# A change to a kernel

A Trainium2 kernel in raw Bass. Each change is traced through the code before it is run; then its result is given, and at the end why.

## The inputs

From the reference program:

~~~python
kernel_name = 'mk_gnn_ffn_d2_gnn_r8_006e86'
~~~

The reference program's inputs, by name, type and shape:

~~~text
x: float32 [1250, 512]
src: int32 [21250]
dst: int32 [21250]
edge_attr_128: float32 [21250, 128]
L0_gnn_Wk: float32 [512, 256]
L0_gnn_bk: float32 [256]
L0_gnn_Wq: float32 [512, 256]
L0_gnn_bq: float32 [256]
L0_gnn_Wv: float32 [512, 256]
L0_gnn_bv: float32 [256]
L0_gnn_Wa: float32 [256, 512]
L0_gnn_ba: float32 [512]
L0_gnn_Wf: float32 [512, 512]
L0_gnn_bf: float32 [512]
L0_ffn_router_w: float32 [64, 512]
L0_ffn_bias: float32 [64]
L0_ffn_shared_w_gate: float32 [2, 256, 512]
L0_ffn_shared_w_up: float32 [2, 256, 512]
L0_ffn_shared_w_down: float32 [2, 512, 256]
L0_ffn_w_gate: float32 [64, 256, 512]
L0_ffn_w_up: float32 [64, 256, 512]
L0_ffn_w_down: float32 [64, 512, 256]
L1_gnn_W1: float32 [512, 640]
L1_gnn_b1: float32 [512]
L1_gnn_W2: float32 [512, 512]
L1_gnn_b2: float32 [512]
L1_gnn_W_ih: float32 [1536, 512]
L1_gnn_W_hh: float32 [1536, 512]
L1_gnn_b_ih: float32 [1536]
L1_gnn_b_hh: float32 [1536]
L1_gnn_gamma: float32 [512]
L1_gnn_beta: float32 [512]
L1_gnn_run_mean: float32 [512]
L1_gnn_run_var: float32 [512]
L1_ffn_grid: float32 [12]
L1_ffn_w1_base: float32 [256, 512]
L1_ffn_w1_spline: float32 [256, 512, 8]
L1_ffn_w2_base: float32 [512, 256]
L1_ffn_w2_spline: float32 [512, 256, 8]
~~~

## The kernel

This version passes the check below. Parts that the changes do not touch are left out, as marked.

~~~python
from contextlib import ExitStack
import concourse.bass as bass
from concourse import mybir
ALU = mybir.AluOpType
ACT = mybir.ActivationFunctionType
AX_X = mybir.AxisListType.X
F32 = mybir.dt.float32
F32R = mybir.dt.float32r
F16 = mybir.dt.float16
I32 = mybir.dt.int32
U32 = mybir.dt.uint32
RMAX = bass.bass_isa.ReduceOp.max
P = 128
N = 1250
D = 512
KD = D // P
NB = 10
B = N // NB
E = 21250
T = E // B
TU = 4
U = -(-T // TU)
W = 125
ED = 128
H, DH = 8, 32
HV = H * DH
NE, TOPK = 64, 6
CAP = int(N * TOPK * 2.0 / NE)
CH = CAP // 2
# ... lines 30 to 35 left out
SPANS = [(0, 512), (512, 512), (1024, N - 1024)]
# ... lines 37 to 46 left out
class Core:
    def __init__(self, nc, ctx):
        self.nc, self.sems, self.loads = nc, [], []
        sb = lambda name, shape, dt: ctx.enter_context(nc.sbuf_tensor(name, shape, dt))
        self.xT = sb("xT", [P, KD, N], F32)
        self.nT = sb("nT", [P, KD, N], F32)
# ... lines 53 to 63 left out
        self.one = sb("one", [P, 1], F32)
# ... lines 65 to 68 left out
        self.ps = ctx.enter_context(nc.psum_tensor("ps", [P, 8, 512], F32))
        self.psf = self.ps[:, :, :].rearrange("p b c -> p (b c)")
    def sem(self, name):
        self.sems.append(self.nc.alloc_semaphore(name=name))
        return self.sems[-1]
# ... lines 74 to 77 left out
    def ahead(self, stack, name, shape, source):
        buf = stack.enter_context(self.nc.sbuf_tensor(name, shape, F32))
        self.loads.append((buf, source, self.sem(name + "_in")))
        return buf, self.loads[-1][2]
    def p(self, name, i=None, rows=P):
        a, b = COL[name]
        return self.par[0:rows, a:b] if i is None else self.par[0:rows, a + i:a + i + 1]
# ... lines 85 to 89 left out
def unit_windows(c, eng, u):
    base = eng.value_load(c.utab[0:1, u:u + 1], min_val=0, max_val=N - 1)
    count = eng.value_load(c.utab[0:1, U + u:U + u + 1], min_val=1, max_val=NB)
    before = eng.value_load(c.utab[0:1, 2 * U + u:2 * U + u + 1], min_val=0, max_val=U * NB)
# ... lines 94 to 96 left out
def setup(c, d):
    nc = c.nc
    s_idx, s_x, s_const, s_fill, s_pad = (c.sem("su_" + n) for n in ("idx", "x", "const", "fill", "pad"))
    with nc.Block() as block:
        @block.sync
        def _(sp):
            sp.dma_start(c.xT[:, :, :], d["xT"]).then_inc(s_x, 16)
            sp.dma_start(c.par[:, :], d["par"]).then_inc(s_x, 16)
            sp.dma_start(c.dstI[:, :], d["dst"]).then_inc(s_idx, 16)
            sp.wait_ge(s_pad, 1)
            sp.dma_start(c.srcI[:, 0:T], d["src"]).then_inc(s_idx, 16)
            sp.wait_ge(s_idx, 32)
            sp.wait_ge(s_x, 32)
        @block.gpsimd
        def _(pool):
            pool.memset(c.srcI[:, :], 0).then_inc(s_pad, 1)
            pool.memset(c.ident[:, :], 0.0).then_inc(s_fill, 1)
            pool.memset(c.zero16[:, :], 0.0)
            pool.memset(c.meanw[:, :], 1.0 / D)
            pool.memset(c.eps[:, :], 1e-5)
            pool.memset(c.one[:, :], 1.0)
            pool.iota(c.iota16[:, :], pattern=[[1, N + W + 1]], base=0, channel_multiplier=0,
                      allow_small_or_imprecise_dtypes=True)
            pool.wait_ge(s_fill, 1)
            pool.affine_select(out=c.ident[:, :], in_=c.ident[:, :], compare_op=ALU.not_equal, fill=1.0,
                               base=0, pattern=[[-1, P]], channel_multiplier=1).then_inc(s_const, 1)
            pool.wait_ge(s_const, 1)
def unit_ranges(c, ctx):
    sb = lambda name, shape, dt: ctx.enter_context(c.nc.sbuf_tensor(name, shape, dt))
    both = sb("both", [P, 2, U * TU], F32)
# ... lines 127 to 141 left out
    s_both, s_most, s_step, s_iota = (c.sem("ur_" + n) for n in ("both", "most", "step", "iota"))
# ... lines 143 to 149 left out
    def dve_part(dve):
        done = [0]
        def then(ins):
            done[0] += 1
            ins.then_inc(s_step, 1)
# ... lines 155 to 163 left out
        dve.tensor_scalar(both[0:B, 1, 0:T], c.dstF[:, 0:T], -1.0, None, ALU.mult).then_inc(s_both, 1)
# ... lines 165 to 190 left out
        then(dve.tensor_scalar(ublo[:, :], low, -1.0, None, ALU.mult))
# ... lines 192 to 194 left out
        then(dve.tensor_reduce(ucnt[:, :], c1[:, :, :].rearrange("p b u -> p u b"), AX_X, ALU.add))
        then(dve.memset(uone[:, :], 1.0))
        then(dve.tensor_tensor_scan(upre[:, :], uone[:, :], ucnt[:, :], 0.0, ALU.mult, ALU.add))
# ... lines 198 to 202 left out
def layernorm(c, name):
    nc = c.nc
    with ExitStack() as ctx:
        sq = ctx.enter_context(nc.sbuf_tensor(name + "sq", [P, KD, N], F32))
        rstd = ctx.enter_context(nc.sbuf_tensor(name + "rstd", [P, N], F32))
        s_mean, s_cent, s_sq, s_var, s_std, s_rstd = (
            c.sem(name + n) for n in ("mean", "cent", "sq", "var", "std", "rstd"))
        mean, var = c.psf[:, 0:N], c.psf[:, 1536:1536 + N]
        all_k = lambda t, w: t.rearrange("p (o n) -> p o n", o=1).broadcast_to([P, KD, w])
        loads, c.loads = c.loads, []
        with nc.Block() as block:
            @block.sync
            def _(sp):
                for buf, source, s in loads:
                    sp.dma_start(buf[(slice(None),) * len(buf.shape)], source).then_inc(s, 16)
            @block.tensor
            def _(pe):
                for a, w in SPANS:
                    for k in range(KD):
                        mm = pe.matmul(mean[:, a:a + w], c.meanw[:, :], c.xT[:, k, a:a + w],
                                       start=(k == 0), stop=(k == KD - 1))
                    mm.then_inc(s_mean, 1)
                for i, (a, w) in enumerate(SPANS):
                    pe.wait_ge(s_sq, i + 1)
                    for k in range(KD):
                        mm = pe.matmul(var[:, a:a + w], c.meanw[:, :], sq[:, k, a:a + w],
                                       start=(k == 0), stop=(k == KD - 1))
                    mm.then_inc(s_var, 1)
            @block.vector
            def _(dve):
                for i, (a, w) in enumerate(SPANS):
                    dve.wait_ge(s_mean, i + 1)
                    dve.tensor_tensor(c.nT[:, :, a:a + w], c.xT[:, :, a:a + w], all_k(mean[:, a:a + w], w),
                                      ALU.subtract).then_inc(s_cent, 1)
                for i, (a, w) in enumerate(SPANS):
                    dve.wait_ge(s_std, i + 1)
                    dve.reciprocal(rstd[:, a:a + w], rstd[:, a:a + w]).then_inc(s_rstd, 1)
                    dve.wait_ge(s_rstd, i + 1)
                    dve.tensor_tensor(c.nT[:, :, a:a + w], c.nT[:, :, a:a + w], all_k(rstd[:, a:a + w], w), ALU.mult)
            @block.scalar
            def _(act):
                for i, (a, w) in enumerate(SPANS):
                    act.wait_ge(s_cent, i + 1)
                    act.activation(sq[:, :, a:a + w], c.nT[:, :, a:a + w], ACT.Square).then_inc(s_sq, 1)
                for i, (a, w) in enumerate(SPANS):
                    act.wait_ge(s_var, i + 1)
                    act.activation(rstd[:, a:a + w], var[:, a:a + w], ACT.Sqrt, bias=c.eps[:, 0:1])\
                        .then_inc(s_std, 1)
def linear(c, pe, weight, source, m, kt, bank):
    at = bank * 512
    for a, w in SPANS:
        for k in range(kt):
            mm = pe.matmul(c.psf[:, at + a:at + a + w], weight(k, m), source(k)[:, a:a + w],
                           start=(k == 0), stop=(k == kt - 1))
    return mm
def tile_sum(c, bank, rows=P):
    return c.psf[0:rows, bank * 512:bank * 512 + N]
def attention(c, d):
    nc = c.nc
    with ExitStack() as ctx:
        sb = lambda name, shape, dt: ctx.enter_context(nc.sbuf_tensor(name, shape, dt))
        aggT = sb("aggT", [P, 2, N], F32)
# ... lines 265 to 271 stand in the diff
        s_qk, s_hi, s_lo, s_v, s_ve, s_st = (
# ... lines 273 to 278 stand in the diff
            block = cx.enter_context(nc.Block())
# ... lines 280 to 285 stand in the diff
                    for part, (t, s) in enumerate(((hi, s_hi), (lo, s_lo))):
                        sp.wait_ge(s, j + 1)
                        sp.dma_start(d["qk"][j // 2, part, j % 2 * P:j % 2 * P + P, :], t[:, j, :].bitcast(F32))\
                            .then_inc(s_st, 16)
                sp.wait_ge(s_st, 16 * 8)
            @block.tensor
            def _(pe):
                pe.wait_ge(s_wqkv, 16)
                for j in range(4):
                    if j >= 2:
                        pe.wait_ge(s_lo, j - 1)
                    linear(c, pe, lambda k, m: wqkv[:, m // 2, k, m % 2 * P:m % 2 * P + P],
                           lambda k: c.nT[:, k, :], j, KD, j % 2 * 3).then_inc(s_qk, 1)
                for b in range(NB):
                    if b >= 2:
                        pe.wait_ge(s_ve, b - 1)
                    for k in range(KD):
                        mm = pe.matmul(c.ps[0:B, 6 + b % 2, 0:HV], c.nT[:, k, b * B:b * B + B],
                                       wqkv[:, 2, k, :], start=(k == 0), stop=(k == KD - 1))
                    mm.then_inc(s_v, 1)
            @block.scalar
            def _(act):
                for j in range(4):
                    act.wait_ge(s_qk, j + 1)
                    act.activation(hi[:, j, :], tile_sum(c, j % 2 * 3), ACT.Identity,
                                   bias=c.p("bq" if j < 2 else "bk", j % 2)).then_inc(s_hi, 1)
            @block.vector
            def _(dve):
                dve_ranges(dve)
                for j in range(4):
                    dve.wait_ge(s_hi, j + 1)
                    dve.scalar_tensor_tensor(lo[:, j, :], tile_sum(c, j % 2 * 3), c.p("bq" if j < 2 else "bk", j % 2),
# ... lines 318 to 325 stand in the diff
        dst1 = hot.enter_context(nc.sbuf_tensor("dst1", [B, TU, B], F16))
# ... lines 327 to 332 stand in the diff
                for b in range(NB):
                    lo, hi, off = block_range(c, dve, b)
                    with dve.Fori(lo, hi) as u:
                        for h in range(TU // 2):
                            dve.wait_ge(s_free, (u + off) * 2 + h + 1)
                            for q in (2 * h, 2 * h + 1):
                                dve.tensor_scalar(dst1[:, q, :], c.iota16[:, b * B:b * B + B],
                                                  c.dstF[:, bass.ds(u * TU + q, 1)], None, ALU.is_equal)
                                ins = dve.tensor_scalar(src1[:, q, :], c.iota16[:, 0:N],
                                                        c.srcF[:, bass.ds(u * TU + q, 1)], None, ALU.is_equal)
                            ins.then_inc(s_hot, 1)
            @block.tensor
            def _(pe):
                pe.sem_inc(s_free, 2 + 2 * U)
                for b in range(NB):
                    lo, hi, off = block_range(c, pe, b)
                    at = b % 2 * 1536
                    if b >= 2:
                        pe.wait_ge(s_out, b - 1)
                    for a, w in SPANS:
                        pe.matmul(c.psf[0:B, at + a:at + a + w], c.zero16[0:1, 0:B], c.zero16[0:1, 0:w],
                                  start=True, stop=False, skip_group_check=True)
                    with pe.Fori(lo, hi) as u:
                        for h in range(TU // 2):
                            pe.wait_ge(s_hot, (u + off) * 2 + h + 1)
                            for q in (2 * h, 2 * h + 1):
                                for a, w in SPANS:
                                    mm = pe.matmul(c.psf[0:B, at + a:at + a + w], dst1[:, q, :],
                                                   src1[:, q, a:a + w], start=False, stop=False,
                                                   skip_group_check=True)
                            mm.then_inc(s_free, 1)
                    for a, w in SPANS:
                        mm = pe.matmul(c.psf[0:B, at + a:at + a + w], c.zero16[0:1, 0:B], c.zero16[0:1, 0:w],
                                       start=False, stop=True, skip_group_check=True)
                    mm.then_inc(s_full, 1)
            @block.scalar
            def _(act):
                for b in range(NB):
                    act.wait_ge(s_full, b + 1)
# ... lines 372 to 489 stand in the diff
                sp.dma_start(waf[:, :, :], d["waf"]).then_inc(s_w, 16)
            @block.tensor
            def _(pe):
                pe.wait_ge(s_w, 16)
                for i, (a, w) in enumerate(SPANS):
                    for bank, first, kt, source, ready, full in ((0, 0, 2, aggT, 2 * (i + 1), s_m1),
                                                                 (KD, 2, KD, o1, KD * (i + 1), s_m2)):
                        pe.wait_ge(s_r if bank == 0 else s_a1, ready)
                        for m in range(KD):
                            if i and bank:
                                pe.wait_ge(s_a2, KD * (i - 1) + m + 1)
                            for k in range(kt):
                                mm = pe.matmul(c.ps[:, bank + m, 0:w], waf[:, first + k, m * P:m * P + P],
                                               source[:, k, a:a + w], start=(k == 0), stop=(k == kt - 1))
                            mm.then_inc(full, 1)
            @block.vector
            def _(dve):
                for i, (a, w) in enumerate(SPANS):
                    for k in range(2):
                        n, dn, ag = 2 * i + k, den[:, k, a:a + w], aggT[:, k, a:a + w]
                        dve.scalar_tensor_tensor(dn, dn, 0.0, dn, ALU.is_equal, ALU.add).then_inc(s_d, 1)
                        dve.wait_ge(s_d, 2 * n + 1)
# ... lines 512 to 520 stand in the diff
            @block.scalar
            def _(act):
                for i, (a, w) in enumerate(SPANS):
                    for bank, to, bias, full, done in ((0, o1, "ba", s_m1, s_a1), (KD, o2, "bf", s_m2, s_a2)):
                        for m in range(KD):
                            act.wait_ge(full, KD * i + m + 1)
                            act.activation(to[:, m, a:a + w], c.ps[:, bank + m, 0:w], ACT.Relu, bias=c.p(bias, m))\
                                .then_inc(done, 1)
def routing(c, d, wexp, s_rgu, s_rdn, ahead):
    nc = c.nc
    with ExitStack() as ctx:
        sb = lambda name, shape, dt: ctx.enter_context(nc.sbuf_tensor(name, shape, dt))
        (wr, s_wr), (wgu, s_wgu), (wdn, s_wdn) = ahead
        RS = 4
        rows = sb("rows", [B, RS, D], F32)
        hs = sb("hs", [P, FS // P, N], F32)
        sg = sb("sg", [P, 2, N], F32)
        pr = sb("pr", [B, NB, NE + 2], F32)
        ex = sb("rex", [B, NB, NE], F32)
        mx = sb("mx", [B, NB], F32)
        den = sb("rden", [B, NB], F32)
# ... lines 542 to 553 left out
        before = sb("before", [B, B], F16)
        ones16 = sb("ones16", [B, B], F16)
        zero = sb("zero", [P, 2 * D], F32)
        s_lg, s_t, s_te, s_gu, s_sg, s_h, s_rank, s_dn, s_x, s_ex0, s_ex, s_mask, s_step, s_entry, \
            s_const, s_zero, s_init, s_scat, s_fill = (c.sem("ro_" + n) for n in (
                "lg", "t", "te", "gu", "sg", "h", "rank", "dn", "x", "ex0", "ex", "mask", "step",
                "entry", "const", "zero", "init", "scat", "fill"))
        s_rs = [c.sem(f"ro_rs{i}") for i in range(RS)]
        with nc.Block() as block:
            @block.sync
            def _(sp):
# ... lines 565 to 568 left out
                for b in range(NB):
                    sp.wait_ge(s_te, b + 1)
                    sp.dma_start(d["nrows"][b * B:b * B + B, :], rows[:, b % RS, :]).then_inc(s_rs[b % RS], 16)
# ... lines 572 to 578 left out
            def _(pool):
# ... lines 580 to 589 left out
                for b in range(NB):
                    pool.wait_ge(s_entry, b + 1)
                    for k in range(TOPK):
                        pool.indirect_dma_start(
                            d["slots"], bass.IndirectOffsetOnAxis(ap=c.kidx[:, b, k:k + 1], axis=0),
# ... lines 595 to 597 left out
            def _(pe):
# ... lines 599 to 638 left out
                for m in range(KD):
                    if m >= 2:
                        pe.wait_ge(s_x, m - 1)
# ... lines 642 to 644 left out
            def _(act):
                act.wait_ge(s_ex0, 1)
                act.activation(ex[:, :, :], ex[:, :, :], ACT.Exp).then_inc(s_ex, 1)
                for b in range(NB):
# ... lines 649 to 651 left out
                    act.activation(rows[:, b % RS, :], c.ps[0:B, b % 2, :], ACT.Copy).then_inc(s_te, 1)
# ... lines 653 to 658 left out
            def _(dve):
                done = [0]
                def then(ins):
                    done[0] += 1
                    ins.then_inc(s_step, 1)
                    dve.wait_ge(s_step, done[0])
                spread = lambda a: a.rearrange("p (b o) -> p b o", o=1).broadcast_to([B, NB, NE])
# ... lines 666 to 671 left out
                dve.tensor_tensor(ex[:, :, :], ex[:, :, :], spread(mx[:, :]), ALU.subtract).then_inc(s_ex0, 1)
                dve.wait_ge(s_ex, 1)
# ... lines 674 to 676 left out
                for b in range(NB):
                    ins = dve.max(v8[:, b, :], pr[:, b, 0:NE])
                then(ins)
                then(dve.memset(v8[:, :, TOPK:8], -1.0))
                for b in range(NB):
                    ins = dve.match_replace(mr[:, b, :], v8[:, b, :], pr[:, b, :], -2.0)
# ... lines 683 to 689 left out
                def hidden(m):
                    dve.wait_ge(s_gu, 2 * m + 2)
                    dve.wait_ge(s_sg, m + 1)
                    dve.tensor_tensor(hs[:, m, :], sg[:, m % 2, :], tile_sum(c, 3), ALU.mult).then_inc(s_h, 1)
# ... lines 694 to 703 left out
                for b in range(NB):
                    ins = dve.max(k8[:, b, :], key[:, b, :])
                then(ins)
                then(dve.tensor_scalar(c.kidx[:, :, :], k8[:, :, 0:TOPK], -1.0, None, ALU.add))
                for b in range(NB):
                    for k in range(TOPK):
                        dve.scalar_tensor_tensor(junk[:, b, k, :], key[:, b, :], k8[:, b, k:k + 1], gate[:, b, :],
                                                 ALU.is_equal, ALU.mult, accum_out=entry[:, b, k, 1:2])
                        ins = dve.tensor_copy(entry[:, b, k, 0:1], tok[:, b:b + 1])
                    ins.then_inc(s_entry, 1)
                for m in range(1, FS // P):
                    hidden(m)
                for m in range(KD):
                    dve.wait_ge(s_dn, m + 1)
                    dve.scalar_tensor_tensor(c.xT[:, m, :], tile_sum(c, m % 2 * 3), 1.0 / SH, c.xT[:, m, :],
                                             ALU.mult, ALU.add).then_inc(s_x, 1)
def experts(c, d, wexp, s_rgu, s_rdn):
    nc = c.nc
    NQ = 4
    with ExitStack() as ctx:
# ... lines 724 to 735 left out
        s_tab, s_idx, s_idn, s_go, s_t, s_xh, s_xl, s_gu, s_sg, s_he, s_hh, s_hl, s_dn, s_y = (
            c.sem("ex_" + n) for n in ("tab", "idx", "idn", "go", "t", "xh", "xl", "gu", "sg", "he", "hh", "hl",
                                       "dn", "y"))
        s_ghi, s_glo, s_dhi, s_dlo = (c.sem("ex_" + n) for n in ("ghi", "glo", "dhi", "dlo"))
        s_g = [c.sem(f"ex_g{i}") for i in range(2)]
        s_st = [c.sem(f"ex_st{i}") for i in range(NQ)]
        ydst = d["yrows"][0:DUMP, :].rearrange("(p e) f -> p e f", p=CH)
        GU, DN = slice(0, WGU), slice(WGU, WEXP)
        with nc.Block() as block:
# ... lines 745 to 771 left out
            def _(pool):
                pool.wait_ge(s_idx, 1)
                with pool.Fori(0, NE // 2) as i:
                    for q in range(2):
                        pool.wait_ge(s_t, i * 2 + q + 1)
                        pool.tensor_copy(idn[:, q, :], idx[:, bass.ds(i * 4 + 2 * q, 2)]).then_inc(s_idn, 1)
                        pool.wait_ge(s_idn, i * 2 + q + 1)
                        pool.sem_inc(s_go, 1)
                        for h in range(2):
                            pool.indirect_dma_start(
                                xg[:, q, h, :], None, d["nrows"],
                                bass.IndirectOffsetOnAxis(ap=idn[:, q, h:h + 1], axis=0)).then_inc(s_g[q], 16)
            @block.tensor
            def _(pe):
                pe.sem_inc(s_t, 2)
# ... lines 787 to 843 left out
            def _(act):
                act.wait_ge(s_idx, 2)
                def weights(e, q, part, raw, size, used, to):
                    s = q % 2
                    act.wait_ge(raw[s], (e - s) * 8 + 16)
                    if not (isinstance(e, int) and e < 2):
                        act.wait_ge(used, (e - 1) * size)
                    act.activation(wh[:, s, part], wexp[:, s, part], ACT.Copy).then_inc(to, 1)
# ... lines 852 to 855 left out
                def columns(e, q):
# ... lines 857 to 860 left out
                    act.activation(xh[:, s, :, :].rearrange("p (j k) n -> p j (k n)", j=2), c.ps[:, 0:2, 0:2 * CAP],
                                   ACT.Copy).then_inc(s_xh, 1)
                def silu(e, q):
# ... lines 864 to 867 left out
                    act.activation(sg[:, s, :], c.ps[:, 2 + 2 * s, 0:2 * CAP], ACT.Silu).then_inc(s_sg, 1)
                def hidden(e, q):
# ... lines 870 to 873 left out
                    act.activation(hh[:, s, :], he[:, s, :], ACT.Copy).then_inc(s_hh, 1)
                def out(e, q):
# ... lines 876 to 878 left out
                    for h in range(2):
                        col = e * 2 + h
                        g = gates[:, col:col + 1] if isinstance(e, int) else gates[:, bass.ds(col, 1)]
                        ins = act.activation(y[:, q, h, :], c.ps[0:CH, 6 + h, :], ACT.Copy, scale=g)
                    ins.then_inc(s_y, 1)
                def step(e, q):
                    one, two = (not (isinstance(e, int) and e + n >= NE) for n in (1, 2))
# ... lines 886 to 909 left out
            def _(dve):
# ... lines 911 to 913 left out
                def weights(e, q, part, first, to):
                    s = q % 2
                    dve.wait_ge(first, e + 1)
                    dve.tensor_tensor(wl[:, s, part], wexp[:, s, part], wh[:, s, part].bitcast(F32), ALU.subtract)\
                        .then_inc(to, 1)
# ... lines 919 to 939 left out
                def step(e, q):
                    one, two = (not (isinstance(e, int) and e + n >= NE) for n in (1, 2))
# ... lines 942 to 963 left out
    PS = 4
    with ExitStack() as ctx:
        part = ctx.enter_context(nc.sbuf_tensor("part", [B, PS, TOPK, D], F32))
        s_p = [c.sem(f"co_p{i}") for i in range(PS)]
        s_sum, s_x = c.sem("co_sum"), c.sem("co_x")
        with nc.Block() as block:
            @block.gpsimd
            def _(pool):
                for b in range(NB):
                    if b >= PS:
                        pool.wait_ge(s_sum, b - PS + 1)
                    for k in range(TOPK):
                        pool.indirect_dma_start(
                            part[:, b % PS, k, :], None, d["yrows"],
                            bass.IndirectOffsetOnAxis(ap=c.kidx[:, b, k:k + 1], axis=0)).then_inc(s_p[b % PS], 16)
            @block.tensor
            def _(pe):
                for b in range(NB):
                    pe.wait_ge(s_p[b % PS], 16 * TOPK * (b // PS + 1))
                    if b >= 2:
                        pe.wait_ge(s_x, b - 1)
                    for m in range(KD):
                        for k in range(TOPK):
                            mm = pe.matmul(c.ps[:, b % 2, m * B:m * B + B], part[:, b % PS, k, m * P:m * P + P],
                                           c.ident[0:B, 0:B], start=(k == 0), stop=(k == TOPK - 1))
                    mm.then_inc(s_sum, 1)
            @block.vector
            def _(dve):
                for b in range(NB):
                    dve.wait_ge(s_sum, b + 1)
                    to = c.xT[:, :, b * B:b * B + B]
                    dve.tensor_tensor(to, to, c.ps[:, b % 2, 0:KD * B].rearrange("p (m n) -> p m n", n=B),
                                      ALU.add).then_inc(s_x, 1)
def feed_forward(c, d):
    nc = c.nc
    with ExitStack() as ctx:
        c.kidx = ctx.enter_context(nc.sbuf_tensor("kidx", [B, NB, TOPK], U32))
        s_rgu, s_rdn = ([c.sem(f"ex_{n}{q}") for q in range(2)] for n in ("rgu", "rdn"))
# ... lines 1002 to 1009 left out
def edge_network(c, d):
    nc = c.nc
    with ExitStack() as ctx:
# ... lines 1013 to 1016 left out
        rows = sb("prow", [B, 2, D], F32)
        s_mm, s_add = (c.sem("ed_" + n) for n in ("mm", "add"))
        s_rs = [c.sem(f"ed_rs{i}") for i in range(2)]
        with nc.Block() as block:
            @block.sync
            def _(sp):
                for b in range(NB):
                    sp.wait_ge(s_add, b + 1)
                    sp.dma_start(d["prows"][b * B:b * B + B, :], rows[:, b % 2, :]).then_inc(s_rs[b % 2], 16)
                for i in range(2):
                    sp.wait_ge(s_rs[i], 16 * NB // 2)
            @block.tensor
            def _(pe):
                pe.wait_ge(s_w1a, 16)
                pe.wait_ge(s_w1b, 16)
                for b in range(NB):
                    if b >= 2:
                        pe.wait_ge(s_add, b - 1)
                    for k in range(KD):
                        mm = pe.matmul(c.ps[0:B, b % 2, :], c.nT[:, k, b * B:b * B + B], w1a[:, k, :],
                                       start=(k == 0), stop=(k == KD - 1))
                    mm.then_inc(s_mm, 1)
            @block.vector
            def _(dve):
                spline_constants(c, dve)
                for b in range(NB):
                    dve.wait_ge(s_mm, b + 1)
                    if b >= 2:
                        dve.wait_ge(s_rs[b % 2], 16 * (b // 2))
                    dve.tensor_tensor(rows[:, b % 2, :], c.ps[0:B, b % 2, :], c.p("b1", rows=B), ALU.add)\
                        .then_inc(s_add, 1)
# ... lines 1048 to 1055 left out
        s_edge, s_pre, s_msg, s_dist, s_hot, s_seg, s_add, s_zero, s_wh, s_wl, s_ah, s_al = (
            c.sem("eg_" + n) for n in ("edge", "pre", "msg", "dist", "hot", "seg", "add", "zero", "wh", "wl", "ah", "al"))
        s_a = [c.sem(f"eg_a{i}") for i in range(2)]
        s_g = [c.sem(f"eg_g{i}") for i in range(4)]
        PAIRS = T // 2
# ... lines 1061 to 1063 left out
        with nc.Block() as block:
            @block.sync
            def _(sp):
                for u in range(U):
                    if u >= 2:
                        sp.wait_ge(s_al, u - 1)
                    w = len(tiles_of(u)) * B
                    sp.dma_start(attr[:, u % 2, 0:w], d["attr"][:, u * TU * B:u * TU * B + w]).then_inc(s_a[u % 2], 16)
            @block.gpsimd
            def _(pool):
                pool.memset(c.ST[:, :, :], 0.0).then_inc(s_zero, 1)
                for t in range(T):
                    p = t // 2
                    if t % 2 == 0 and p >= 4:
                        pool.wait_ge(s_pre, p - 3)
                    pool.indirect_dma_start(
                        pg[:, p % 4, t % 2, :], None, d["prows"],
                        bass.IndirectOffsetOnAxis(ap=c.srcI[:, t:t + 1], axis=0)).then_inc(s_g[p % 4], 16)
            @block.tensor
            def _(pe):
                pe.sem_inc(s_seg, 1)
                def edge(p):
                    u, at = p // 2, p % 3 * 2
# ... lines 1087 to 1095 left out
                def seg(u):
                    base, count, n = unit_windows(c, pe, u)
# ... lines 1098 to 1115 left out
            def _(dve):
                dve.sem_inc(s_add, 1)
# ... lines 1118 to 1124 left out
                def before(p):
                    at = p % 3 * 2
# ... lines 1127 to 1132 left out
                def add(u):
                    base, count, n = unit_windows(c, dve, u)
                    with dve.Fori(0, count) as k:
                        dve.wait_ge(s_seg, n + k + 2)
                        dve.wait_ge(s_add, n + k + 1)
                        to = c.ST[:, :, window(c, base, k)]
                        dve.tensor_tensor(to, to, c.ps[:, ACC, 0:KD * W].rearrange("p (m n) -> p m n", n=W),
                                          ALU.add).then_inc(s_add, 1)
# ... lines 1141 to 1154 left out
            def _(act):
# ... lines 1156 to 1165 left out
                for u in range(U):
# ... lines 1167 to 1172 left out
                    base, count, n = unit_windows(c, act, u)
                    m = len(tiles_of(u))
                    with act.Fori(0, count) as k:
                        act.wait_ge(s_hot, n + k + 1)
                        at = window(c, base, k)
                        for q in range(m):
                            ins = act.activation(dist[:, q, :], c.iota16[:, at], ACT.Square,
# ... lines 1180 to 1185 left out
def cell(c, d, w2, s_w2):
    nc = c.nc
    with ExitStack() as ctx:
# ... lines 1189 to 1200 left out
        sc = sb("sc", [P, KD], F32)
        sh = sb("sh", [P, KD], F32)
        s_whh, s_wih, s_ones, s_diag, s_db, s_dbe, s_mm, s_a, s_free, s_step, s_std, s_r, s_n, s_tn, s_t, s_u, \
            s_x, s_bs = (c.sem("ce_" + n) for n in ("whh", "wih", "ones", "diag", "db", "dbe", "mm", "a", "free",
                                                    "step", "std", "r", "n", "tn", "t", "u", "x", "bs"))
        with nc.Block() as block:
            @block.sync
            def _(sp):
                sp.dma_start(whh[:, :, :], d["whh"]).then_inc(s_whh, 16)
                sp.dma_start(wih[:, :, :], d["wih"]).then_inc(s_wih, 16)
            @block.gpsimd
            def _(pool):
                pool.memset(ones[:, :], 1.0).then_inc(s_ones, 1)
            @block.tensor
            def _(pe):
# ... lines 1216 to 1231 left out
                for m in range(KD):
                    for j, (g, of) in enumerate(((2, "h"), (0, "ih"), (2, "i"), (1, "ih"))):
# ... lines 1234 to 1243 left out
                        at = n % 2 * 1536
# ... lines 1245 to 1317 left out
def message_passing(c, d):
    with ExitStack() as ctx:
        c.ST = ctx.enter_context(c.nc.sbuf_tensor("ST", [P, KD, N + W], F32))
# ... lines 1321 to 1351 left out
def spline_network(c, d):
    nc = c.nc
    with ExitStack() as ctx:
# ... lines 1355 to 1367 left out
        s_ws1, s_ws1o, s_ws2, s_x, s_sq, s_cube, s_r, s_lf, s_rt, s_ft, s_si, s_mm, s_sum, s_h, s_o = (
# ... lines 1369 to 1376 left out
        def passes(eng, one, end=NB):
# ... lines 1378 to 1384 left out
        def scale(eng, w, i):
            return eng.tensor_scalar(w[:, :, 1 + i, :], w[:, :, 1 + i, :], kcol(C0, i), None, ALU.mult)
        with nc.Block() as block:
            @block.gpsimd
            def _(pool):
# ... lines 1390 to 1400 left out
                def one(t, y):
# ... lines 1402 to 1405 left out
            def _(dve):
# ... lines 1407 to 1412 left out
                def output(t, y):
                    dve.wait_ge(s_sum, t + 1)
                    to = c.xT[:, :, (t - 2) * B:(t - 1) * B] if fixed(t) else c.xT[:, :, bass.ds((t - 2) * B, B)]
                    dve.tensor_tensor(to, to, c.ps[:, 2 + y, 0:KD * B].rearrange("p (m n) -> p m n", n=B),
                                      ALU.add).then_inc(s_o, 1)
                def one(t, y):
# ... lines 1419 to 1450 left out
            def _(act):
# ... lines 1452 to 1455 left out
                def one(t, y):
# ... lines 1457 to 1484 left out
            def _(pe):
                pe.sem_inc(s_mm, RF)
                def one(t, y):
# ... lines 1488 to 1498 left out
                    for f in range(NF):
# ... lines 1500 to 1503 left out
                        for w, K, first, M, out in layers:
# ... lines 1505 to 1509 left out
                            for m in range(M):
                                for k in range(K):
                                    a = (first + k) * B
                                    mm = pe.matmul(out[:, m * B:m * B + B], w[:, k, f, m * P:m * P + P],
                                                   ft[:, f % RF, a:a + B], start=False, stop=False,
                                                   skip_group_check=True)
# ... lines 1516 to 1521 left out
def finish(c, d):
    s_out = c.sem("out")
    with c.nc.Block() as block:
        @block.sync
        def _(sp):
            sp.dma_start(d["out"], c.xT[:, :, :]).then_inc(s_out, 16)
            sp.wait_ge(s_out, 16)
# ... lines 1529 to 1540 left out
    a["xT"] = tile(v["x"].T)
# ... lines 1542 to 1587 left out
~~~

## The check

Each version is built for the chip and then run in the instruction-level simulator with its race detector on. The run must end, and the outputs must be finite and agree with the reference within bounds. A version can fail by a data race, a semaphore race, a deadlock, NaN or inf, wrong values, a read of memory that it has not written, or a refusal by the build. The simulator fills memory that was never written with NaN and refuses most reads of bytes that still belong to an earlier tile.

## Change 1, to the kernel above

~~~diff
--- before.py
+++ after.py
@@ -265,7 +265,7 @@
         den = sb("den", [P, 2, N], F32)
         mid = ctx.enter_context(ExitStack())
         sm = lambda name, shape, dt: mid.enter_context(nc.sbuf_tensor(name, shape, dt))
-        va = sm("va", [B, NB, HV], F32)
+        vs = sm("vs", [B, NB, H, 2 * DH], F32)
         w_stack = ctx.enter_context(ExitStack())
         wqkv, s_wqkv = c.ahead(w_stack, "wqkv", [P, 3, KD, HV], d["wqkv"])
         layernorm(c, "ln0_")
@@ -273,6 +273,7 @@
             c.sem("pj_" + n) for n in ("qk", "hi", "lo", "v", "ve", "st"))
         with ExitStack() as cx:
             sp_ = lambda name, shape, dt: cx.enter_context(nc.sbuf_tensor(name, shape, dt))
+            by_head = lambda t: t.rearrange("p (h d) -> p h d", d=DH)
             hi = sp_("qkhi", [P, 4, N], F32R)
             lo = sp_("qklo", [P, 4, N], F32R)
             pool_ranges, dve_ranges = unit_ranges(c, cx)
@@ -280,6 +281,7 @@
             @block.gpsimd
             def _(pool):
                 pool_ranges(pool)
+                pool.memset(vs[:, :, :, DH:], 1.0)
             @block.sync
             def _(sp):
                 for j in range(4):
@@ -318,8 +320,8 @@
                                              hi[:, j, :].bitcast(F32), ALU.add, ALU.subtract).then_inc(s_lo, 1)
                 for b in range(NB):
                     dve.wait_ge(s_v, b + 1)
-                    dve.tensor_tensor(va[:, b, :], c.ps[0:B, 6 + b % 2, 0:HV], c.p("bv", rows=B), ALU.add)\
-                        .then_inc(s_ve, 1)
+                    dve.tensor_tensor(vs[:, b, :, 0:DH], by_head(c.ps[0:B, 6 + b % 2, 0:HV]),
+                                      by_head(c.p("bv", rows=B)), ALU.add).then_inc(s_ve, 1)
         w_stack.close()
         count = sm("count", [B, NB, N], F32)
         hot = mid.enter_context(ExitStack())
@@ -327,6 +329,9 @@
         src1 = hot.enter_context(nc.sbuf_tensor("src1", [B, TU, N], F16))
         s_hot, s_free, s_full, s_out = (c.sem("ct_" + n) for n in ("hot", "free", "full", "out"))
         with nc.Block() as block:
+            @block.gpsimd
+            def _(pool):
+                pool.tensor_tensor(c.xT[:, :, :], c.xT[:, :, :], c.nT[:, :, :], ALU.add)
             @block.vector
             def _(dve):
                 dve.sem_inc(s_hot, 2 * U)
@@ -372,118 +377,126 @@
                     act.activation(count[:, b, :], tile_sum(c, b % 2 * 3, B), ACT.Copy,
                                    accum_out=c.deg[:, b:b + 1]).then_inc(s_out, 1)
         hot.close()
-        EX, HG = 4, P // DH
-        STEPS = HG * NB
-        AHEAD = 2
-        qs = sm("qs", [P, 2, N], F32R)
-        ks = sm("ks", [P, 2, N], F32R)
-        ex = sm("ex", [B, EX, N], F32)
-        vs = sm("vs", [B, 2, NB, 2 * DH], F32)
-        s_sc, s_ex, s_wt, s_av, s_acc, s_ev, s_one, s_vs = (
-            c.sem("at_" + n) for n in ("sc", "ex", "wt", "av", "acc", "ev", "one", "vs"))
-        s_stk = [c.sem(f"at_stk{i}") for i in range(2)]
+        PAIRS, SLOTS, AHEAD = H // 2, 6, 2
+        STEPS = PAIRS * NB
+        qs = sm("qs", [P, 4, N], F32R)
+        ks = sm("ks", [P, 4, N], F32R)
+        more = sm("more", [B, SLOTS - KD, N], F32)
+        raw = sm("raw", [P, 2, N], F32)
+        s_sc, s_ex, s_wt, s_av, s_raw = (c.sem("at_" + n) for n in ("sc", "ex", "wt", "av", "raw"))
+        s_stk = [c.sem(f"at_stk{i}") for i in range(4)]
+        s_out = [c.sem(f"at_out{i}") for i in range(2)]
         scale = DH ** -0.5
-        def sums(y, part, a=0, w=N, rows=DH):
-            r = y % 2 * 2 * DH + part * DH
-            return c.psf[r:r + rows, a:a + w]
-        SB, NS = 5, len(SPANS)
-        def scores(at, j):
-            return c.ps[0:B, 3 + (at * NS + j) % SB, 0:SPANS[j][1]]
+        MAIN = 2 * 512
+        REST = N - MAIN
+        PARTS = ("first", "rests", "second")
+        def pair_weights(t):
+            slot = 2 * t % SLOTS
+            return c.nT[0:B, slot:slot + 2, :] if slot < KD else more[:, :, :]
+        def pair_scores(part):
+            bank = {"first": 3, "rests": 5, "second": 6}[part]
+            return c.ps[0:B, bank, 0:2 * REST] if part == "rests" else c.psf[0:B, bank * 512:bank * 512 + MAIN]
         with nc.Block() as block:
             @block.sync
             def _(sp):
-                def stack(head, y):
+                def stack(head):
+                    y = head % 4
                     for g in range(P // DH):
                         for to, which, part in ((qs, 0, g // 2), (ks, 1, g % 2)):
                             sp.dma_start(to[g * DH:g * DH + DH, y, :].bitcast(F32),
                                          d["qk"][which, part, head * DH:head * DH + DH, :]).then_inc(s_stk[y], 16)
-                for head in range(H):
-                    if head >= 2:
-                        sp.wait_ge(s_sc, (head - 1) * NB * NS)
-                    stack(head, head % 2)
-                sp.wait_ge(s_sc, (H - 1) * NB * NS)
-                stack(0, 0)
-            @block.gpsimd
-            def _(pool):
-                def take(head):
-                    pool.tensor_copy(vs[:, head % 2, :, 0:DH], va[:, :, head * DH:head * DH + DH]).then_inc(s_vs, 1)
-                pool.memset(vs[:, :, :, :], 1.0).then_inc(s_one, 1)
-                pool.wait_ge(s_one, 1)
-                take(0)
-                take(1)
-                for head in range(2, H):
-                    pool.wait_ge(s_acc, head - 1)
-                    take(head)
+                def spread(pair):
+                    sp.wait_ge(s_raw, pair + 1)
+                    for y in range(2):
+                        head = 2 * pair + y
+                        rows = slice(head % 4 * DH, head % 4 * DH + DH)
+                        for to, r in ((aggT, y * 2 * DH), (den, y * 2 * DH + DH)):
+                            sp.dma_start(to[rows, head // 4, :], raw[r:r + DH, pair % 2, :])\
+                                .then_inc(s_out[pair % 2], 16)
+                for head in range(4):
+                    stack(head)
+                for pair in range(PAIRS):
+                    if pair + 2 < PAIRS:
+                        sp.wait_ge(s_sc, (pair + 1) * NB * 3)
+                        for y in range(2):
+                            stack(2 * pair + 4 + y)
+                    spread(pair)
+                for i in range(2):
+                    sp.wait_ge(s_out[i], 64 * (PAIRS // 2))
             @block.tensor
             def _(pe):
-                pe.sem_inc(s_av, EX)
-                pe.sem_inc(s_ev, 2)
-                def score(i, at):
-                    i, at = i + at // STEPS, at % STEPS
-                    y, b = at // NB, at % NB
+                def scores(t):
+                    pair, b = t // NB, t % NB
                     if b == 0:
-                        pe.wait_ge(s_stk[y % 2], (i * (HG // 2) + y // 2) * 128 + 128)
-                    for j, (a, w) in enumerate(SPANS):
-                        pe.wait_ge(s_ex, (i * STEPS + at) * NS + j + 1)
-                        pe.matmul(scores(at, j), ks[:, y % 2, b * B:b * B + B], qs[:, y % 2, a:a + w],
-                                  start=True, stop=True).then_inc(s_sc, 1)
-                def values(i, at):
-                    y, b = at // NB, at % NB
-                    head = i * HG + y
-                    if b == 0:
-                        pe.wait_ge(s_ev, head + 1)
-                        pe.wait_ge(s_vs, head + 1)
-                    pe.wait_ge(s_wt, i * STEPS + at + 1)
+                        for y in range(2):
+                            head = 2 * pair + y
+                            pe.wait_ge(s_stk[head % 4], 128 * (head // 4 + 1))
+                    for i, part in enumerate(PARTS):
+                        if t:
+                            pe.wait_ge(s_ex, 3 * (t - 1) + i + 1)
+                        to = pair_scores(part)
+                        if part == "rests":
+                            runs = [(y, MAIN, REST, y * REST) for y in range(2)]
+                        else:
+                            runs = [(i // 2, a, 512, a) for a in range(0, MAIN, 512)]
+                        for y, a, w, at in runs:
+                            head = 2 * pair + y
+                            mm = pe.matmul(to[:, at:at + w], ks[:, head % 4, b * B:b * B + B],
+                                           qs[:, head % 4, a:a + w], start=True, stop=True, skip_group_check=True)
+                        mm.then_inc(s_sc, 1)
+                def values(t):
+                    pair, b = t // NB, t % NB
+                    if b == 0 and pair:
+                        pe.wait_ge(s_raw, pair)
+                    pe.wait_ge(s_wt, 2 * t + 2)
                     for a, w in SPANS:
-                        mm = pe.matmul(sums(y, 0, a, w, 2 * DH), vs[:, y % 2, b, :], ex[:, at % EX, a:a + w],
-                                       start=(b == 0), stop=(b == NB - 1), skip_group_check=True)
+                        for y in range(2):
+                            mm = pe.matmul(c.psf[y * 2 * DH:y * 2 * DH + 2 * DH, a:a + w], vs[:, b, 2 * pair + y, :],
+                                           pair_weights(t)[:, y, a:a + w], start=(b == 0), stop=(b == NB - 1),
+                                           skip_group_check=True)
                     mm.then_inc(s_av, 1)
-                    if b == NB - 1:
-                        pe.wait_ge(s_av, i * STEPS + at + 1 + EX)
-                        pe.sem_inc(s_acc, 1)
-                for at in range(AHEAD):
-                    score(0, at)
-                with pe.Fori(0, H // HG) as i:
-                    for at in range(STEPS - 1):
-                        score(i, at + AHEAD)
-                        values(i, at)
-                    values(i, STEPS - 1)
-                    score(i, STEPS - 1 + AHEAD)
+                for t in range(AHEAD):
+                    scores(t)
+                for t in range(STEPS):
+                    if t + AHEAD < STEPS:
+                        scores(t + AHEAD)
+                    values(t)
             @block.scalar
             def _(act):
-                act.sem_inc(s_ex, SB)
-                def gather(i, y):
-                    act.wait_ge(s_acc, i * HG + y + 1)
-                    rows = slice(y * DH, y * DH + DH)
-                    for part, to in ((1, den), (0, aggT)):
-                        ins = act.activation(to[rows, bass.ds(i, 1), :].rearrange("p a n -> p (a n)"),
-                                             sums(y, part), ACT.Copy)
-                    ins.then_inc(s_ev, 1)
-                with act.Fori(0, H // HG) as i:
-                    for at in range(STEPS):
-                        act.wait_ge(s_av, i * STEPS + at + 1)
-                        for j, (a, w) in enumerate(SPANS):
-                            act.wait_ge(s_sc, (i * STEPS + at) * NS + j + 1)
-                            act.activation(ex[:, at % EX, a:a + w], scores(at, j), ACT.Exp, scale=scale)\
-                                .then_inc(s_ex, 1)
-                        if at % NB == 3 and at > NB:
-                            gather(i, at // NB - 1)
-                    gather(i, HG - 1)
-                act.wait_ge(s_wt, H * NB)
-                act.sem_inc(s_ex, AHEAD * NS - SB)
+                def take(pair):
+                    act.wait_ge(s_av, (pair + 1) * NB)
+                    if pair >= 2:
+                        act.wait_ge(s_out[pair % 2], 64 * (pair // 2))
+                    act.activation(raw[:, pair % 2, :], c.psf[:, 0:N], ACT.Copy).then_inc(s_raw, 1)
+                for t in range(STEPS):
+                    if t >= SLOTS // 2:
+                        act.wait_ge(s_av, t - SLOTS // 2 + 1)
+                    for i, part in enumerate(PARTS):
+                        act.wait_ge(s_sc, 3 * t + i + 1)
+                        at, to = pair_scores(part), pair_weights(t)
+                        if part == "rests":
+                            ins = act.activation(to[:, :, MAIN:], at.rearrange("p (y n) -> p y n", y=2), ACT.Exp,
+                                                 scale=scale)
+                        else:
+                            ins = act.activation(to[:, i // 2, 0:MAIN], at, ACT.Exp, scale=scale)
+                        ins.then_inc(s_ex, 1)
+                    if t >= NB and t % NB == AHEAD - 1:
+                        take(t // NB - 1)
+                take(PAIRS - 1)
             @block.vector
             def _(dve):
-                with dve.Fori(0, H // HG) as i:
-                    for at in range(STEPS):
-                        dve.wait_ge(s_ex, (i * STEPS + at + 1) * NS + SB)
-                        dve.tensor_tensor(ex[:, at % EX, :], ex[:, at % EX, :], count[:, at % NB, :], ALU.mult)\
+                for t in range(STEPS):
+                    for y in range(2):
+                        dve.wait_ge(s_ex, 3 * t + y + 2)
+                        to = pair_weights(t)[:, y, :]
+                        dve.tensor_tensor(to, to, count[:, t % NB, :], ALU.mult)\
                             .then_inc(s_wt, 1)
         mid.close()
         o1 = sb("o1", [P, KD, N], F32)
         o2 = sb("o2", [P, KD, N], F32)
         waf = sb("waf", [P, 6, D], F32)
-        s_w, s_d, s_r, s_m1, s_m2, s_a1, s_a2, s_x = (
-            c.sem("ao_" + n) for n in ("w", "d", "r", "m1", "m2", "a1", "a2", "x"))
+        s_w, s_d, s_r, s_m1, s_m2, s_a1, s_a2 = (
+            c.sem("ao_" + n) for n in ("w", "d", "r", "m1", "m2", "a1", "a2"))
         with nc.Block() as block:
             @block.sync
             def _(sp):
@@ -512,9 +525,6 @@
                         dve.reciprocal(dn, dn).then_inc(s_d, 1)
                         dve.wait_ge(s_d, 2 * n + 2)
                         dve.scalar_tensor_tensor(ag, ag, 0.0, dn, ALU.max, ALU.mult).then_inc(s_r, 1)
-                for k in range(KD):
-                    dve.tensor_tensor(c.xT[:, k, :], c.xT[:, k, :], c.nT[:, k, :], ALU.add).then_inc(s_x, 1)
-                dve.wait_ge(s_x, KD)
                 for i, (a, w) in enumerate(SPANS):
                     dve.wait_ge(s_a2, KD * (i + 1))
                     dve.tensor_tensor(c.xT[:, :, a:a + w], c.xT[:, :, a:a + w], o2[:, :, a:a + w], ALU.add)
~~~

### Trace

1. The hunks in order.
- `va` becomes `vs` [B, NB, H, 2*DH]; `by_head` is added.
- Projection block: Pool memsets `vs[..., DH:]` to 1.0, and DVE writes `vs[:, b, :, 0:DH]`.
- Count block: Pool adds `c.nT` into `c.xT`.
- Attention block rewritten: `qs`/`ks` get 4 slots, weights live in `c.nT` and `more`, and `raw` is staged. Scores use banks 3-7 and sums banks 0-2. Semaphores are `s_sc, s_ex, s_wt, s_av, s_raw, s_stk[4], s_out[2]`.
- Output block: `s_x` and the `xT += nT` loop are removed.

2. Who writes `vs`? Pool writes columns 32..63 of each head and DVE columns 0..31, so the bytes are disjoint. The DVE operands are [125,8,32] on all three sides, with only one PSUM input. PE reads `vs` two blocks later. The `s_ve` increment still sits on the DVE instruction, so bank 6+b%2 reuse is unchanged. The Pool memset carries no increment, so its order rests on the block boundary. Layernorm's last DVE multiply into `nT` also carries none and is read by PE in the following block, so the boundary must order compute results.

3. Pool's add in the count block: does anyone else touch `xT` or `nT` there? DVE reads `iota16`, `dstF` and `srcF`; PE reads `zero16`, `dst1` and `src1`; ACT writes `count` and `deg`. None overlap. All operands are SBUF, which is legal for Pool. `nT` becomes weight storage only in the next block. The removed loop did the same sum, and `xT += o2` remains behind `s_a2`.

4. Is `nT` needed after attention with its old contents? `edge_network` reads it, but it waits on `s_w1a`. Such `ahead` loads are issued only inside a `layernorm`, which rewrites `nT` first. The call site itself is left out. The output block's printed lines no longer read `nT`.

5. Space in the attention block, per partition: `xT`+`nT` 40000, `aggT`+`den` 20000, `vs` 10*8*64*4 = 20480, `count` 50000, `qs`+`ks` 40000, `more` 10000, `raw` 10000. That is 190480 bytes. The Trainium skill's SBUF page leaves about 208 KiB = 212992, so 22512 remain for constants. The nameable ones are `iota16` 2752, `ident` 512, `meanw` 512, four index tables near 690 each, `zero16` at least 1024, and `utab` about 516. `par` holds at least 256+512 columns, about 3.1 KB. That comes to roughly 11-12 KB. The exact declarations are left out; about 10 KB appears spare.

6. Stacks: each head issues 8 DMAs, so +128. PE waits `128 * (head // 4 + 1)`. Head 0 waits 128; head 4 (slot 0) waits 256. SP issues heads 4 and 5 after `s_sc` >= 30, when all scores of pair 0 (t=0..9, three increments each) are done. Heads 6 and 7 come after 60, when pair 1 is finished with slots 2 and 3. The first 128 were already waited for by those scores, so the counts cannot mix.

7. Score banks: "first" writes psf 1536..2559, banks 3 and 4, head y=0. "rests" writes bank 5 columns 0..225 and 226..451. "second" writes banks 6 and 7 with y = i//2 = 1. Could the second `start=True` in bank 5 damage the first result? `first_mm` clears bits, not data, and nothing accumulates there afterwards, so no. Reuse: `scores(t)` part i waits `s_ex` >= 3(t-1)+i+1, exactly the exp of the same part at t-1. For t=1 these are 1, 2, 3; for t=39, 115, 116, 117. ACT reads a part only after `s_sc` >= 3t+i+1.

8. Weight slots: 2t%6 gives 0, 2, 4; slot 4 picks `more` [125,2,1250]. ACT at t=3 waits `s_av` >= 1, meaning values(0) finished with slot 0; at t=39 it waits 37, meaning values(36), slot 72%6 = 0, as is 78%6. DVE y=0 waits 3t+2, after "first" and "rests"; y=1 waits 3t+3. While DVE works on y=0, ACT's "second" writes only row 1, columns 0..1023. The rests exp has shape [125,2,226] on both sides. PE waits `s_wt` >= 2t+2, both multiplies done. No stale or half-written weight is left.

9. Sums: y=0 lands on partitions 0..63 and y=1 on 64..127, M=64, banks 0..2 by span. Both heads open a group in one bank at b=0: does y=1's `start` clear y=0's bits? Per the Trainium skill's PSUM page the zero region is bank times the 32-partition quadrants written, so {0,1} and {2,3} are independent. Each head's groups within the quadrants use disjoint banks. The increment on the last matmul covers earlier ones, since that skill's TensorE page says matmuls complete in program order.

10. Evacuation: `take(0)` runs at ACT t=11 after `s_av` >= 10, and `values(10)` waits `s_raw` >= 1. Is there a cycle? Before `values(10)`, PE issues `scores(12)`, needing `s_ex` up to 36, i.e. the exps of t=11, which precede `take(0)` on ACT. Exps of t=11 need `scores(11)`, issued before `values(9)`, and `s_av` >= 9, i.e. values(8). `take(0)` needs values(9), which needs `s_wt` 20 from DVE at t=9. All progress. Takes 1 and 2 fall at t=21 and 31 with the same offsets; `take(3)` follows the loop with `s_av` >= 40.

11. SP order: wait 30, stacks 4 and 5, `spread(0)` waits `s_raw` 1; then wait 60, stacks 6 and 7, `spread(1)`. `scores(30)` needs heads 6 and 7, blocked only by `take(0)` and `scores(19)`, both earlier. `take(2)` waits `s_out[0]` >= 64, four DMAs of `spread(0)`; `take(3)` waits `s_out[1]` >= 64 from `spread(1)`, issued after `take(1)`. Final waits are 128 each, matching two pairs. The name `s_out` is rebound only after the count block closes.

12. Layout: head = 2*pair+y goes to rows head%4*32, index head//4, as the former `gather` placed it. `raw` rows y*64..+31 are values and y*64+32..+63 the ones-sums, matching `vs` columns. All `aggT`/`den` rows are written before SP leaves the block. `raw` itself is filled by ACT on all 128 partitions, every one written by PE.

13. No fault follows from the printed lines. The riskiest new access is ACT overwriting `nT` slots still being multiplied or read by PE; `act.wait_ge(s_av, t - SLOTS // 2 + 1)` closes it. Remaining doubt lies in the unseen constant sizes against about 22 KB, and in the unincremented Pool add crossing a block boundary. The forecast is a pass.

Verdict before the run: it passes the check (chance of passing: 83 in 100).

### Result

The version passed the check. It also gave the right result on a Trainium2 chip.

## Why change 1 passed

A near version failed with a data race:

~~~text
PsumBankConflict: PSUM bank conflict (core 0): PE WRITE(ps) and the earlier Activation READ(ps) both use PSUM bank 5, partitions 0-31, and nothing orders them: the earlier instruction is Activation instruction #21 and engine PE is only synchronized with Activation instructions through #20.
Prior Instruction I-2653 : ACT Activation wait:S[at_sc]>=1 out=[dt.float32@nT_set:[[5000, 125], [1, 1250]]] in=[dt.float32@ps_set+1536:[[4096, 125], [1, 1250]], 0, 0.1767766952966369, 0] func=ActivationFunctionType.Exp  update:S[at_ex]++1
[cut]
~~~

From that version to this one (the hunks that bear on the fault; 3 others are left out):

~~~diff
--- before.py
+++ after.py
@@ -388,14 +388,13 @@
         s_out = [c.sem(f"at_out{i}") for i in range(2)]
         scale = DH ** -0.5
-        SC = 3 * 512
-        def weights(t, y):
-            slot = (2 * t + y) % SLOTS
-            return c.nT[0:B, slot, :] if slot < KD else more[:, slot - KD, :]
-        def pieces(y):
-            a, at = 0, SC + y * N
-            while a < N:
-                w = min(512 - at % 512, N - a)
-                yield a, at, w
-                a, at = a + w, at + w
+        MAIN = 2 * 512
+        REST = N - MAIN
+        PARTS = ("first", "rests", "second")
+        def pair_weights(t):
+            slot = 2 * t % SLOTS
+            return c.nT[0:B, slot:slot + 2, :] if slot < KD else more[:, :, :]
+        def pair_scores(part):
+            bank = {"first": 3, "rests": 5, "second": 6}[part]
+            return c.ps[0:B, bank, 0:2 * REST] if part == "rests" else c.psf[0:B, bank * 512:bank * 512 + MAIN]
         with nc.Block() as block:
             @block.sync
@@ -429,12 +428,19 @@
                 def scores(t):
                     pair, b = t // NB, t % NB
-                    for y in range(2):
-                        head = 2 * pair + y
-                        if b == 0:
+                    if b == 0:
+                        for y in range(2):
+                            head = 2 * pair + y
                             pe.wait_ge(s_stk[head % 4], 128 * (head // 4 + 1))
+                    for i, part in enumerate(PARTS):
                         if t:
-                            pe.wait_ge(s_ex, 2 * (t - 1) + y + 1)
-                        for a, at, w in pieces(y):
-                            mm = pe.matmul(c.psf[0:B, at:at + w], ks[:, head % 4, b * B:b * B + B],
+                            pe.wait_ge(s_ex, 3 * (t - 1) + i + 1)
+                        to = pair_scores(part)
+                        if part == "rests":
+                            runs = [(y, MAIN, REST, y * REST) for y in range(2)]
+                        else:
+                            runs = [(i // 2, a, 512, a) for a in range(0, MAIN, 512)]
+                        for y, a, w, at in runs:
+                            head = 2 * pair + y
+                            mm = pe.matmul(to[:, at:at + w], ks[:, head % 4, b * B:b * B + B],
                                            qs[:, head % 4, a:a + w], start=True, stop=True, skip_group_check=True)
                         mm.then_inc(s_sc, 1)
@@ -464,10 +470,15 @@
                     act.activation(raw[:, pair % 2, :], c.psf[:, 0:N], ACT.Copy).then_inc(s_raw, 1)
                 for t in range(STEPS):
-                    for y in range(2):
-                        act.wait_ge(s_sc, 2 * t + y + 1)
-                        if t >= SLOTS // 2:
-                            act.wait_ge(s_av, t - SLOTS // 2 + 1)
-                        act.activation(weights(t, y), c.psf[0:B, SC + y * N:SC + y * N + N], ACT.Exp, scale=scale)\
-                            .then_inc(s_ex, 1)
+                    if t >= SLOTS // 2:
+                        act.wait_ge(s_av, t - SLOTS // 2 + 1)
+                    for i, part in enumerate(PARTS):
+                        act.wait_ge(s_sc, 3 * t + i + 1)
+                        at, to = pair_scores(part), pair_weights(t)
+                        if part == "rests":
+                            ins = act.activation(to[:, :, MAIN:], at.rearrange("p (y n) -> p y n", y=2), ACT.Exp,
+                                                 scale=scale)
+                        else:
+                            ins = act.activation(to[:, i // 2, 0:MAIN], at, ACT.Exp, scale=scale)
+                        ins.then_inc(s_ex, 1)
                     if t >= NB and t % NB == AHEAD - 1:
                         take(t // NB - 1)
~~~

The place most easily broken is PSUM bank 5, which holds the last 226 columns of both heads' scores.

In the near version `pieces(y)` packed the two heads' scores end to end. Head 0 filled psf 1536 to 2785, ending in bank 5 at column 225. Head 1 began at 2786, in bank 5 at column 226. The last head 0 matmul raised `s_sc` to 1 and freed the exp, while PE went on to head 1. At t = 0 the `if t:` guard gave it no `s_ex` wait.

The message prints that exp: `wait:S[at_sc]>=1`, reading `ps_set+1536` for 1250 columns. It says PE is synchronized only through #20, and the read is #21. The PE write is head 1's first piece of `scores(0)`: every later score write to bank 5 waits for `s_ex` of at least 1, which this exp raises. The columns are disjoint, but the message counts the bank, as does the Trainium skill's PSUM page (bank and quadrant, not address).

Now `pair_scores` gives bank 5 to "rests" alone. `runs = [(y, MAIN, REST, y * REST) for y in range(2)]` writes both tails before one `mm.then_inc(s_sc, 1)`, and one exp reads both. `pe.wait_ge(s_ex, 3 * (t - 1) + i + 1)` holds the next write until that exp ends. "first" and "second" own banks 3-4 and 6-7.

The trace in hindsight. The forecast was right. Step 7 decided it: bank 5 holds only "rests", and each rewrite waits for the same part's exp at t-1, which is 115, 116 and 117 at t=39. It asked about cleared bits there rather than a bank collision, but its bank map and waits close the collision too.

The recount gives 190480 bytes, spare 22512, and matching waits in steps 6, 8, 10 and 11.

Step 4 leaned on a left-out call site, step 5 on left-out declarations, and steps 2 and 3 on block boundaries ordering instructions without increments. The simulator pass settles that the build fits and that these boundaries satisfied its race detector. The separate chip run gave right results.

To carry over. When scores of several heads are packed across PSUM banks, list which parts share a bank and quadrant, and check that no reader is released while PE still has a write to that bank and quadrant that does not wait for that reader, the first trip included, where the reuse wait is skipped.
